# Finer-grained first projection in attention, and a rescheduled second layer norm (statistics, deviation, shift, normalise) across the Vector, GpSimd and Scalar engines, with separate handling of the last graphs

A Trainium2 kernel in raw Bass, reviewed for correctness before it was run.

## The reference

~~~python
import numpy as np
import jax
import jax.numpy as jnp
def _softmax(x, axis=-1):
    return jax.nn.softmax(x, axis=axis)
def _gelu(x):
    return jax.nn.gelu(x, approximate=True)
def _silu(x):
    return jax.nn.silu(x)
def _sigmoid(x):
    return jax.nn.sigmoid(x)
def _layernorm(x, axis=-1, eps=1e-05):
    m = jnp.mean(x, axis=axis, keepdims=True)
    v = jnp.var(x, axis=axis, keepdims=True)
    return (x - m) / jnp.sqrt(v + eps)
def _scatter_add(tgt, idx, src, axis=0):
    return tgt.at[idx].add(src)
def _segment_sum(src, seg, n):
    return jax.ops.segment_sum(src, seg, n)
kernel_name = 'mk_adj_resnorm_d2_adj_r2_b9aadf'
def setup_inputs(seed: int=0):
    np.random.seed(seed)
    _w = jnp.asarray
    def _rec_inputs():
        import jax
        import jax.numpy as jnp
        _gk = jax.random.key(seed)
        x = 7.22e-05 + 1 * jax.random.normal(jax.random.fold_in(_gk, 1), (16, 512, 256), jnp.float32)
        _a = jax.random.bernoulli(jax.random.fold_in(_gk, 2), 0.00390625, (16, 512, 512))
        _a = jnp.logical_or(_a, jnp.swapaxes(_a, -1, -2))
        _a = jnp.logical_or(_a, jnp.eye(512, dtype=bool))
        _af = _a.astype(jnp.float32)
        _af = _af * jax.random.uniform(jax.random.fold_in(_gk, 3), (16, 512, 512), jnp.float32, 0.05, 1)
        adj = _af
        return (x, adj)
    x, adj = _rec_inputs()
    def _L0_gnn_setup():
        import jax, jax.numpy as jnp
        import numpy as np
        key = jax.random.key(seed)
        k1, k2, k3 = jax.random.split(key, 3)
        B, N, F, D = (8, 1024, 256, 256)
        x = jax.random.normal(k1, (B, N, F), dtype=jnp.float32)
        a = jax.random.uniform(k2, (B, N, N), dtype=jnp.float32)
        kernel = jax.random.normal(k3, (F, D), dtype=jnp.float32) * (1.0 / np.sqrt(F))
        return {'x': x, 'a': a, 'kernel': kernel}
    _L0_gnn_all = _L0_gnn_setup()
    _L0_gnn_in = {k: v for k, v in _L0_gnn_all.items() if k in ('kernel',)}
    del _L0_gnn_all
    def _L1_gnn_setup():
        import jax, jax.numpy as jnp
        import numpy as np
        B, N, D = (8, 1024, 256)
        key = jax.random.key(seed)
        ks = jax.random.split(key, 8)
        scale = 0.5 / np.sqrt(D)
        x = jax.random.normal(ks[0], (B, N, D), dtype=jnp.float32)
        adj = jax.random.uniform(ks[1], (B, N, N), dtype=jnp.float32)
        Wq_w = jax.random.normal(ks[2], (D, D), dtype=jnp.float32) * scale
        Wk_w = jax.random.normal(ks[3], (D, D), dtype=jnp.float32) * scale
        Wv_w = jax.random.normal(ks[4], (D, D), dtype=jnp.float32) * scale
        Wq_b = jnp.zeros((D,), dtype=jnp.float32)
        Wk_b = jnp.zeros((D,), dtype=jnp.float32)
        Wv_b = jnp.zeros((D,), dtype=jnp.float32)
        return {'x': x, 'adj': adj, 'Wq_w': Wq_w, 'Wq_b': Wq_b, 'Wk_w': Wk_w, 'Wk_b': Wk_b, 'Wv_w': Wv_w, 'Wv_b': Wv_b}
    _L1_gnn_all = _L1_gnn_setup()
    _L1_gnn_in = {k: v for k, v in _L1_gnn_all.items() if k in ('Wq_w', 'Wq_b', 'Wk_w', 'Wk_b', 'Wv_w', 'Wv_b')}
    del _L1_gnn_all
    return {'x': x, 'adj': adj, 'L0_gnn_kernel': _L0_gnn_in['kernel'], 'L1_gnn_Wq_w': _L1_gnn_in['Wq_w'], 'L1_gnn_Wq_b': _L1_gnn_in['Wq_b'], 'L1_gnn_Wk_w': _L1_gnn_in['Wk_w'], 'L1_gnn_Wk_b': _L1_gnn_in['Wk_b'], 'L1_gnn_Wv_w': _L1_gnn_in['Wv_w'], 'L1_gnn_Wv_b': _L1_gnn_in['Wv_b']}
def reference(x, adj, L0_gnn_kernel, L1_gnn_Wq_w, L1_gnn_Wq_b, L1_gnn_Wk_w, L1_gnn_Wk_b, L1_gnn_Wv_w, L1_gnn_Wv_b):
    import jax
    import jax.numpy as jnp
    def _L0_gnn_ref(x, a, kernel):
        import jax, jax.numpy as jnp
        import numpy as np
        t = jnp.einsum('bnm,bmf->bnf', a, x)
        out = jnp.einsum('bnf,fd->bnd', t, kernel)
        out = jax.nn.relu(out)
        mask = (jnp.sum((x != 0).astype(jnp.float32), axis=-1, keepdims=True) > 0).astype(jnp.float32)
        return out * mask
    def _L1_gnn_ref(x, adj, Wq_w, Wq_b, Wk_w, Wk_b, Wv_w, Wv_b):
        import jax, jax.numpy as jnp
        import numpy as np
        B, N, D = (8, 1024, 256)
        query = jnp.einsum('bnd,od->bno', x, Wq_w) + Wq_b
        keyt = jnp.einsum('bnd,od->bno', x, Wk_w) + Wk_b
        value = jnp.einsum('bnd,od->bno', x, Wv_w) + Wv_b
        weight = jnp.einsum('bqd,bkd->bqk', query, keyt)
        weight = adj * jnp.exp(weight)
        weight = weight / jnp.sum(weight, axis=2, keepdims=True)
        return jnp.einsum('bqk,bkd->bqd', weight, value)
    x = _layernorm(x + _L0_gnn_ref(x, adj, L0_gnn_kernel), axis=-1)
    x = _layernorm(x + _L1_gnn_ref(x, adj, L1_gnn_Wq_w, L1_gnn_Wq_b, L1_gnn_Wk_w, L1_gnn_Wk_b, L1_gnn_Wv_w, L1_gnn_Wv_b), axis=-1)
    return x
_drawn_inputs = setup_inputs
def setup_inputs(seed=0):
    import zlib
    import numpy as np
    out = dict(_drawn_inputs(seed))
    spreads = {'L1_gnn_Wq_b': (0.0, 0.1), 'L1_gnn_Wk_b': (0.0, 0.1), 'L1_gnn_Wv_b': (0.0, 0.1)}
    factors = {}
    for name, (base, spread) in spreads.items():
        noise = np.random.default_rng([zlib.crc32(name.encode()), seed]).standard_normal(out[name].shape)
        drawn = base * np.exp(spread * noise) if base else spread * noise
        out[name] = jnp.asarray(drawn.astype(out[name].dtype))
    for name, factor in factors.items():
        out[name] = (out[name] * factor).astype(out[name].dtype)
    return out
~~~

## The kernel before

This version passed the check below.

~~~python
import concourse.bass as bass
from concourse import mybir
from contextlib import ExitStack
P = 128
GRAPHS = 16
NODES = 512
FEATURES = 256
BLOCKS = NODES // P
CHUNKS = FEATURES // P
HALF = NODES // 2
VCOLS = FEATURES + 2
BANK = 512
EPS = 1e-5
def build(nc, x, adj_t, w0, wq_bq, wk, wv_t, bq_rep, bk_col, bv_rep, identity, out):
    f32, f32r = mybir.dt.float32, mybir.dt.float32r
    ALU, ACT, AX = mybir.AluOpType, mybir.ActivationFunctionType, mybir.AxisListType
    with ExitStack() as ctx:
        def sbuf(name, shape, dtype=f32):
            return ctx.enter_context(nc.sbuf_tensor(name, shape, dtype))
        def sem(name):
            return ctx.enter_context(nc.semaphore(name))
        adj = sbuf("adj", [P, 2, BLOCKS, NODES])
        xin = sbuf("xin", [P, 2, BLOCKS, FEATURES])
        adj_h = sbuf("adj_h", [P, BLOCKS, NODES], f32r)
        adj_l = sbuf("adj_l", [P, BLOCKS, NODES], f32r)
        x_h = sbuf("x_h", [P, BLOCKS, FEATURES], f32r)
        x_l = sbuf("x_l", [P, BLOCKS, FEATURES], f32r)
        t_h = sbuf("t_h", [P, 2, CHUNKS, HALF], f32r)
        t_l = sbuf("t_l", [P, 2, CHUNKS, HALF], f32r)
        r = sbuf("r", [P, BLOCKS, FEATURES])
        x1 = sbuf("x1", [P, BLOCKS, FEATURES])
        x1b = sbuf("x1b", [P, BLOCKS, FEATURES])
        x1t_h = sbuf("x1t_h", [P, CHUNKS, NODES], f32r)
        x1t_l = sbuf("x1t_l", [P, CHUNKS, NODES], f32r)
        y_h = sbuf("y_h", [P, CHUNKS, NODES], f32r)
        y_l = sbuf("y_l", [P, CHUNKS, NODES], f32r)
        v_h = sbuf("v_h", [P, BLOCKS, VCOLS], f32r)
        v_l = sbuf("v_l", [P, BLOCKS, VCOLS], f32r)
        c_key = sbuf("c_key", [P, BLOCKS])
        expo = sbuf("expo", [P, BLOCKS, NODES])
        wgt = sbuf("wgt", [P, BLOCKS, NODES])
        wgt_h = sbuf("wgt_h", [P, BLOCKS, NODES], f32r)
        wgt_l = sbuf("wgt_l", [P, BLOCKS, NODES], f32r)
        u = sbuf("u", [P, BLOCKS, FEATURES])
        yout = sbuf("yout", [P, 2, BLOCKS, FEATURES])
        xmax = sbuf("xmax", [P, BLOCKS])
        mask = sbuf("mask", [P, BLOCKS])
        neg_half = sbuf("neg_half", [P, BLOCKS])
        stats1 = sbuf("stats1", [P, BLOCKS, 6])
        mv1 = sbuf("mv1", [P, BLOCKS, 2])
        var1 = sbuf("var1", [P, BLOCKS])
        rstd1 = sbuf("rstd1", [P, BLOCKS])
        mrstd1 = sbuf("mrstd1", [P, BLOCKS])
        shift1 = sbuf("shift1", [P, BLOCKS])
        rsum = sbuf("rsum", [P, BLOCKS])
        stats2 = sbuf("stats2", [P, BLOCKS, 6])
        mv2 = sbuf("mv2", [P, BLOCKS, 2])
        var2 = sbuf("var2", [P, BLOCKS])
        rstd2 = sbuf("rstd2", [P, BLOCKS])
        shift2 = sbuf("shift2", [P, BLOCKS])
        ident = sbuf("ident", [P, P])
        w0_f = sbuf("w0_f", [P, CHUNKS, FEATURES])
        w0_h = sbuf("w0_h", [P, CHUNKS, FEATURES], f32r)
        w0_l = sbuf("w0_l", [P, CHUNKS, FEATURES], f32r)
        wq_f = sbuf("wq_f", [P, CHUNKS, VCOLS])
        wk_f = sbuf("wk_f", [P, CHUNKS, FEATURES])
        wv_f = sbuf("wv_f", [P, CHUNKS, VCOLS])
        wv_h = sbuf("wv_h", [P, CHUNKS, VCOLS], f32r)
        wv_l = sbuf("wv_l", [P, CHUNKS, VCOLS], f32r)
        wqk_h = sbuf("wqk_h", [P, CHUNKS, FEATURES], f32r)
        wqk_l = sbuf("wqk_l", [P, CHUNKS, FEATURES], f32r)
        bqr = sbuf("bqr", [P, CHUNKS, P])
        bkc = sbuf("bkc", [P, CHUNKS])
        bv = sbuf("bv", [P, FEATURES])
        y_bias = sbuf("y_bias", [P, CHUNKS])
        bqbk = sbuf("bqbk", [P, 1])
        psum = ctx.enter_context(nc.psum_tensor("psum", [P, 8, BANK], f32))
        Y_BANK = [0, 1]
        V_BANK = 2
        S_BANK = [6, 7, 0, 1]
        T_BANK = [2, 3]
        O_BANK = [4, 5]
        X1T_BANK = [4, 5]
        Q_BANK = [6, 7, 3, 2]
        FOLD_BANK = [0, 1]
        BIAS_BANK = 6
        x_in = [sem("x_in0"), sem("x_in1")]
        adj_in = [sem("adj_in0"), sem("adj_in1")]
        adj0_in = [sem(f"adj0_in{k}") for k in range(BLOCKS)]
        stored = [sem("stored0"), sem("stored1")]
        last_stored = [sem("last_stored0"), sem("last_stored1")]
        w0_in, wk_in, wq_in, wv_in, bv_in, id_in = (
            sem(n) for n in ("w0_in", "wk_in", "wq_in", "wv_in", "bv_in", "id_in"))
        bk_in, bqr_in = sem("bk_in"), sem("bqr_in")
        const_set, w0h_out, w0l_out = sem("const_set"), sem("w0h_out"), sem("w0l_out")
        fold_mm, bias_mm, bias_out = sem("fold_mm"), sem("bias_mm"), sem("bias_out")
        wqkh_out, wqkl_out = sem("wqkh_out"), sem("wqkl_out")
        wvc_out, wvh_out, wvl_out = sem("wvc_out"), sem("wvh_out"), sem("wvl_out")
        xh_out, xl_out = sem("xh_out"), sem("xl_out")
        adjh_out, adjl_out = sem("adjh_out"), sem("adjl_out")
        t_mm, th_out, tl_out = sem("t_mm"), sem("th_out"), sem("tl_out")
        o_mm, r_out = sem("o_mm"), sem("r_out")
        mask_max, mask_out = sem("mask_max"), sem("mask_out")
        mv1_out, var1_out = sem("mv1_out"), sem("var1_out")
        rstd1_out, mrstd1_out = sem("rstd1_out"), sem("mrstd1_out")
        shift1_out, x1_out, x1_out_act = sem("shift1_out"), sem("x1_out"), sem("x1_out_act")
        x1b_out = sem("x1b_out")
        x1t_mm, x1th_out, x1tl_out = sem("x1t_mm"), sem("x1th_out"), sem("x1tl_out")
        y_mm, yh_out, yl_out = sem("y_mm"), sem("yh_out"), sem("yl_out")
        v_mm, vh_out, vl_out = sem("v_mm"), sem("vh_out"), sem("vl_out")
        c_out = sem("c_out")
        s_mm, exp_out = sem("s_mm"), sem("exp_out")
        wgt_out, wgth_out, wgtl_out = sem("wgt_out"), sem("wgth_out"), sem("wgtl_out")
        q_mm, rsum_out, u_out = sem("q_mm"), sem("rsum_out"), sem("u_out")
        mv2_out, var2_out, rstd2_out, shift2_out = sem("mv2_out"), sem("var2_out"), sem("rstd2_out"), sem("shift2_out")
        norm_out = sem("norm_out")
        def reach(engine, semaphore, i, m, each, nth):
            value = m * each + nth
            if isinstance(i, int):
                if i * each + value > 0:
                    engine.wait_ge(semaphore, i * each + value)
            else:
                engine.wait_ge(semaphore, i * each + value)
        def reach_dma(engine, by_parity, i, m, earlier=0):
            value = 16 * (m // 2 + 1 - earlier)
            if isinstance(i, int):
                if 8 * i + value > 0:
                    engine.wait_ge(by_parity[m % 2], 8 * i + value)
            else:
                engine.wait_ge(by_parity[m % 2], i * 8 + value)
        def exists(i, m):
            return not isinstance(i, int) or 0 <= i + m < GRAPHS
        def is_first(i, m):
            return isinstance(i, int) and i + m == 0
        def is_last(i, m):
            return isinstance(i, int) and i + m == GRAPHS - 1
        def each_turn(engine, turn):
            for b in range(-1, 2):
                turn(0, b)
            with engine.Fori(1, GRAPHS // 2 - 1) as pair:
                for m in range(2):
                    turn(pair * 2, m)
            for b in range(GRAPHS - 2, GRAPHS + 1):
                turn(0, b)
        def graph(dram, i, m):
            return dram[bass.ds(i + m, 1), :, :].rearrange("g p n -> (g p) n")
        def passes(high, low, moving_high, moving_low):
            return ((high, moving_high), (high, moving_low), (low, moving_high))
        def low_last(high, low, moving_high, moving_low):
            return ([(high, mv, c) for c in range(CHUNKS) for mv in (moving_high, moving_low)]
                    + [(low, moving_high, c) for c in range(CHUNKS)])
        block = ctx.enter_context(nc.Block())
        @block.sync
        def _(sp):
            def load_x(i, m):
                sp.dma_start(xin[:, m % 2].rearrange("p k f -> p (k f)"), graph(x, i, m)).then_inc(x_in[m % 2], 16)
            def store_pair(pair):
                cols = slice(2 * pair * FEATURES, 2 * (pair + 1) * FEATURES)
                sp.dma_start(out[GRAPHS - 1, :, cols],
                             yout[:, (GRAPHS - 1) % 2, 2 * pair:2 * pair + 2, :].rearrange("p k f -> p (k f)")
                             ).then_inc(last_stored[pair], 16)
            def load_adj(i, m):
                sp.dma_start(adj[:, m % 2].rearrange("p k n -> p (k n)"), graph(adj_t, i, m)).then_inc(adj_in[m % 2], 16)
            load_x(0, 0)
            for k in range(BLOCKS):
                sp.dma_start(adj[:, 0, k, :], adj_t[0, :, k * NODES:(k + 1) * NODES]).then_inc(adj0_in[k], 16)
            for tile, dram, loaded in ((w0_f, w0, w0_in), (wk_f, wk, wk_in), (wq_f, wq_bq, wq_in), (wv_f, wv_t, wv_in)):
                sp.dma_start(tile[:, :, :].rearrange("p k f -> p (k f)"), dram).then_inc(loaded, 16)
            sp.dma_start(ident[:, :], identity).then_inc(id_in, 16)
            sp.dma_start(bkc[:, :], bk_col).then_inc(bk_in, 16)
            sp.dma_start(bqr[:, :, :].rearrange("p k f -> p (k f)"), bq_rep).then_inc(bqr_in, 16)
            sp.dma_start(bv[:, :], bv_rep).then_inc(bv_in, 16)
            load_x(0, 1)
            load_adj(0, 1)
            def turn(i, m):
                if exists(i, m) and exists(i, m + 2):
                    reach(sp, r_out, i, m, 2, 2)
                    load_x(i, m + 2)
                if exists(i, m - 1):
                    if is_last(i, m - 1):
                        sp.wait_ge(norm_out, 2 * GRAPHS)
                        store_pair(1)
                    else:
                        reach(sp, norm_out, i, m - 1, 2, 2)
                        sp.dma_start(graph(out, i, m - 1), yout[:, (m - 1) % 2].rearrange("p k f -> p (k f)")
                                     ).then_inc(stored[(m - 1) % 2], 16)
                if exists(i, m) and exists(i, m + 2):
                    reach(sp, wgt_out, i, m, 4, 4)
                    load_adj(i, m + 2)
                if is_last(i, m):
                    sp.wait_ge(norm_out, 2 * GRAPHS - 1)
                    store_pair(0)
            each_turn(sp, turn)
            sp.wait_ge(stored[0], 16 * GRAPHS // 2)
            sp.wait_ge(stored[1], 16 * (GRAPHS // 2 - 1))
            for pair in range(2):
                sp.wait_ge(last_stored[pair], 16)
        @block.tensor
        def _(pe):
            def fold_weights():
                pe.wait_ge(wk_in, 16)
                pe.wait_ge(wq_in, 16)
                for c in range(CHUNKS):
                    for o in range(CHUNKS):
                        last = nc.tensor.matmul(psum[:, FOLD_BANK[c], 0:VCOLS], wk_f[:, o, c * P:(c + 1) * P],
                                                wq_f[:, o, :], start=(o == 0), stop=(o == CHUNKS - 1))
                last.then_inc(fold_mm, 1)
            def fold_biases():
                pe.wait_ge(bk_in, 16)
                pe.wait_ge(bqr_in, 16)
                for c in range(CHUNKS):
                    for o in range(CHUNKS):
                        nc.tensor.matmul(psum[:, BIAS_BANK, c:c + 1], wq_f[:, o, c * P:(c + 1) * P], bkc[:, o:o + 1],
                                         start=(o == 0), stop=(o == CHUNKS - 1))
                for o in range(CHUNKS):
                    last = nc.tensor.matmul(psum[:, BIAS_BANK, CHUNKS:CHUNKS + 1], bqr[:, o, :], bkc[:, o:o + 1],
                                            start=(o == 0), stop=(o == CHUNKS - 1))
                last.then_inc(bias_mm, 1)
            def make_y(i, m):
                reach(pe, x1th_out, i, m, 2, 2)
                for fo in range(CHUNKS):
                    bank = psum[:, Y_BANK[fo], :]
                    cols = slice(fo * P, (fo + 1) * P)
                    for n, (w, mv) in enumerate(((wqk_h, x1t_h), (wqk_l, x1t_h), (wqk_h, x1t_l))):
                        if fo == 0 and n == 2:
                            reach(pe, x1tl_out, i, m, 2, 2)
                        for c in range(CHUNKS):
                            last = nc.tensor.matmul(bank, w[:, c, cols], mv[:, c, :], start=(n == 0 and c == 0),
                                                    stop=(n == 2 and c == CHUNKS - 1))
                    last.then_inc(y_mm, 1)
            def make_v(i, m):
                reach(pe, u_out, i, m - 1, 4, 4)
                for k in range(BLOCKS):
                    rows = slice(k * P, (k + 1) * P)
                    for n, (st, mv, c) in enumerate(low_last(x1t_h, x1t_l, wv_h, wv_l)):
                        last = nc.tensor.matmul(psum[:, V_BANK + k, 0:VCOLS], st[:, c, rows], mv[:, c, :],
                                                start=(n == 0), stop=(n == 3 * CHUNKS - 1))
                    if k % 2:
                        last.then_inc(v_mm, 1)
            def make_scores(i, m):
                reach(pe, yh_out, i, m, 2, 2)
                reach(pe, yl_out, i, m, 2, 2)
                for k in range(BLOCKS):
                    rows = slice(k * P, (k + 1) * P)
                    for n, (st, mv, c) in enumerate(low_last(y_h, y_l, x1t_h, x1t_l)):
                        last = nc.tensor.matmul(psum[:, S_BANK[k], :], st[:, c, rows], mv[:, c, :],
                                                start=(n == 0), stop=(n == 3 * CHUNKS - 1))
                    last.then_inc(s_mm, 1)
            def make_t(i, m):
                reach(pe, xh_out, i, m, 1, 1)
                reach(pe, xl_out, i, m, 1, 1)
                reach(pe, vl_out, i, m - 1, 2, 2)
                for half in range(2):
                    nodes = slice(half * HALF, (half + 1) * HALF)
                    for f in range(CHUNKS):
                        cols = slice(f * P, (f + 1) * P)
                        for k in range(BLOCKS):
                            if half == 0 and f == 0:
                                reach(pe, adjh_out, i, m, 4, k + 1)
                                reach(pe, adjl_out, i, m, 4, k + 1)
                            for n, (st, mv) in enumerate(passes(x_h, x_l, adj_h, adj_l)):
                                last = nc.tensor.matmul(psum[:, T_BANK[half], f * HALF:(f + 1) * HALF],
                                                        st[:, k, cols], mv[:, k, nodes],
                                                        start=(k == 0 and n == 0), stop=(k == BLOCKS - 1 and n == 2))
                    last.then_inc(t_mm, 1)
            def make_o(i, m):
                for half in range(2):
                    reach(pe, th_out, i, m, 2, half + 1)
                    for k in range(2):
                        rows = slice(k * P, (k + 1) * P)
                        for n, (st, mv, c) in enumerate(low_last(t_h, t_l, w0_h, w0_l)):
                            if k == 0 and n == 2 * CHUNKS:
                                reach(pe, tl_out, i, m, 2, half + 1)
                            last = nc.tensor.matmul(psum[:, O_BANK[half], k * FEATURES:(k + 1) * FEATURES],
                                                    st[:, half, c, rows], mv[:, c, :],
                                                    start=(n == 0), stop=(n == 3 * CHUNKS - 1))
                    last.then_inc(o_mm, 1)
            def make_attention(i, m, q):
                if q == 0:
                    reach(pe, vh_out, i, m, 2, 2)
                    reach(pe, vl_out, i, m, 2, 2)
                rows = slice(q * P, (q + 1) * P)
                for k in range(BLOCKS):
                    if q == 0:
                        reach(pe, wgth_out, i, m, 4, k + 1)
                        reach(pe, wgtl_out, i, m, 4, k + 1)
                    for n, (st, mv) in enumerate(passes(wgt_h, wgt_l, v_h, v_l)):
                        last = nc.tensor.matmul(psum[:, Q_BANK[q], 0:VCOLS], st[:, k, rows], mv[:, k, :],
                                                start=(k == 0 and n == 0), stop=(k == BLOCKS - 1 and n == 2))
                last.then_inc(q_mm, 1)
            def make_x1t(i, m):
                for k in range(BLOCKS):
                    if k % 2 == 0:
                        reach(pe, x1_out, i, m, 2, k // 2 + 1)
                    else:
                        reach(pe, x1_out_act, i, m, 2, k // 2 + 1)
                    for c in range(CHUNKS):
                        last = nc.tensor.transpose(psum[:, X1T_BANK[c], k * P:(k + 1) * P],
                                                   x1[:, k, c * P:(c + 1) * P], ident[:, :])
                last.then_inc(x1t_mm, 1)
            def turn(i, m):
                if exists(i, m):
                    if is_first(i, m):
                        pe.wait_ge(wqkh_out, 1)
                        pe.wait_ge(wqkl_out, 1)
                    make_y(i, m)
                    if is_first(i, m):
                        pe.wait_ge(wvh_out, 1)
                        pe.wait_ge(wvl_out, 1)
                    make_v(i, m)
                    make_scores(i, m)
                if exists(i, m + 1):
                    make_t(i, m + 1)
                    if is_first(i, m + 1):
                        pe.wait_ge(w0h_out, 1)
                        pe.wait_ge(w0l_out, 1)
                    make_o(i, m + 1)
                    if is_first(i, m + 1):
                        fold_weights()
                if exists(i, m):
                    for q in range(3):
                        make_attention(i, m, q)
                if exists(i, m + 1):
                    if is_first(i, m + 1):
                        pe.wait_ge(id_in, 16)
                    make_x1t(i, m + 1)
                    if is_first(i, m + 1):
                        fold_biases()
                if exists(i, m):
                    make_attention(i, m, 3)
            each_turn(pe, turn)
        @block.scalar
        def _(act):
            flat = lambda t: t[:, :, :].rearrange("p a b -> p (a b)")
            nc.scalar.preload_act_table(ACT.Exp)
            def split_x(i, m):
                reach_dma(act, x_in, i, m)
                nc.scalar.activation(flat(x_h), xin[:, m % 2].rearrange("p k f -> p (k f)"), ACT.Copy).then_inc(xh_out, 1)
            def split_adj(i, m, k):
                if is_first(i, m):
                    act.wait_ge(adj0_in[k], 16)
                elif k == 0:
                    reach_dma(act, adj_in, i, m, earlier=(m + 1) % 2)
                nc.scalar.activation(adj_h[:, k, :], adj[:, m % 2, k, :], ACT.Copy).then_inc(adjh_out, 1)
            split_x(0, 0)
            def normalise(i, m, pair):
                reach(act, shift2_out, i, m, 2, pair + 1)
                if pair == 0:
                    reach_dma(act, stored, i, m - 2)
                for k in (2 * pair, 2 * pair + 1):
                    last = nc.scalar.activation(yout[:, m % 2, k, :], u[:, k, :], ACT.Identity,
                                                bias=shift2[:, k:k + 1], scale=rstd2[:, k:k + 1])
                last.then_inc(norm_out, 1)
            def turn(i, m):
                now, after = exists(i, m), exists(i, m + 1)
                if after:
                    split_adj(i, m + 1, 0)
                    split_adj(i, m + 1, 1)
                for fo in range(CHUNKS):
                    if now:
                        if is_first(i, m) and fo == 0:
                            act.wait_ge(bias_out, 1)
                        reach(act, y_mm, i, m, 2, fo + 1)
                        nc.scalar.activation(y_h[:, fo, :], psum[:, Y_BANK[fo], :], ACT.Identity,
                                             bias=y_bias[:, fo:fo + 1]).then_inc(yh_out, 1)
                    if after:
                        split_adj(i, m + 1, 2 + fo)
                if is_first(i, m + 1):
                    act.wait_ge(w0_in, 16)
                    nc.scalar.activation(flat(w0_h), flat(w0_f), ACT.Copy).then_inc(w0h_out, 1)
                if now:
                    for pair in range(2):
                        reach(act, v_mm, i, m, 2, pair + 1)
                        nc.scalar.activation(v_h[:, 2 * pair:2 * pair + 2, 0:FEATURES],
                                             psum[:, V_BANK + 2 * pair:V_BANK + 2 * pair + 2, 0:FEATURES],
                                             ACT.Copy).then_inc(vh_out, 1)
                if exists(i, m - 1):
                    if not is_last(i, m - 1):
                        normalise(i, m - 1, 0)
                    normalise(i, m - 1, 1)
                def split_weights(k):
                    reach(act, wgt_out, i, m, 4, k + 1)
                    nc.scalar.activation(wgt_h[:, k, :], wgt[:, k, :], ACT.Copy).then_inc(wgth_out, 1)
                if now:
                    reach(act, c_out, i, m, 1, 1)
                    for k in range(BLOCKS):
                        reach(act, s_mm, i, m, 4, k + 1)
                        nc.scalar.activation(expo[:, k, :], psum[:, S_BANK[k], :], ACT.Exp,
                                             bias=c_key[:, k:k + 1]).then_inc(exp_out, 1)
                        if k:
                            split_weights(k - 1)
                    split_weights(BLOCKS - 1)
                if after:
                    for half in range(2):
                        reach(act, t_mm, i, m + 1, 2, half + 1)
                        nc.scalar.activation(t_h[:, half].rearrange("p c n -> p (c n)"), psum[:, T_BANK[half], :],
                                             ACT.Copy).then_inc(th_out, 1)
                if exists(i, m + 2) and exists(i, m + 1):
                    split_x(i, m + 2)
                if after:
                    for half in range(2):
                        k = 2 * half + 1
                        reach(act, shift1_out, i, m + 1, 2, half + 1)
                        nc.scalar.activation(x1[:, k, :], r[:, k, :], ACT.Identity, bias=shift1[:, k:k + 1],
                                             scale=mrstd1[:, k:k + 1]).then_inc(x1_out_act, 1)
                if is_first(i, m + 1):
                    act.wait_ge(fold_mm, 1)
                    nc.scalar.activation(wqk_h[:, :, :], psum[:, 0:2, 0:FEATURES], ACT.Copy).then_inc(wqkh_out, 1)
                    act.wait_ge(wvc_out, 1)
                    nc.scalar.activation(flat(wv_h), flat(wv_f), ACT.Copy).then_inc(wvh_out, 1)
                if after:
                    reach(act, x1t_mm, i, m + 1, 1, 1)
                    for c in range(CHUNKS):
                        nc.scalar.activation(x1t_h[:, c, :], psum[:, X1T_BANK[c], :], ACT.Copy).then_inc(x1th_out, 1)
                if is_last(i, m):
                    normalise(i, m, 0)
            each_turn(act, turn)
        @block.vector
        def _(dve):
            flat = lambda t: t[:, :, :].rearrange("p a b -> p (a b)")
            as32 = lambda ap: ap.bitcast(f32)
            nc.vector.memset(neg_half[:, :], -0.5).then_inc(const_set, 1)
            nc.vector.memset(as32(v_h[:, :, FEATURES:FEATURES + 1]), 1.0)
            nc.vector.memset(as32(v_h[:, :, FEATURES + 1:VCOLS]), 0.0)
            nc.vector.memset(as32(v_l[:, :, FEATURES:VCOLS]), 0.0)
            def find_mask(i, m):
                reach_dma(dve, x_in, i, m)
                nc.vector.tensor_reduce(xmax[:, :], xin[:, m % 2], AX.X, ALU.max,
                                        apply_absolute_value=True).then_inc(mask_max, 1)
                reach(dve, mask_max, i, m, 1, 1)
                nc.vector.tensor_scalar(mask[:, :], xmax[:, :], 0.0, None, ALU.is_gt).then_inc(mask_out, 1)
            def add_attention(i, m, queries):
                for q in queries:
                    reach(dve, q_mm, i, m, 4, q + 1)
                    nc.vector.reciprocal(rsum[:, q:q + 1], psum[:, Q_BANK[q], FEATURES:FEATURES + 1]).then_inc(rsum_out, 1)
                if queries[0] == 0:
                    reach(dve, x1b_out, i, m, 1, 1)
                for q in queries:
                    reach(dve, rsum_out, i, m, 4, q + 1)
                    nc.vector.scalar_tensor_tensor(u[:, q, :], psum[:, Q_BANK[q], 0:FEATURES], rsum[:, q:q + 1],
                                                   x1b[:, q, :], ALU.mult, ALU.add).then_inc(u_out, 1)
            def sum_statistics(i, m, queries):
                for q in queries:
                    reach(dve, u_out, i, m, 4, q + 1)
                    nc.vector.bn_stats(stats2[:, q, :], u[:, q, :])
            def find_variance(i, m, pair):
                blocks = slice(2 * pair, 2 * pair + 2)
                dve.drain()
                for q in (2 * pair, 2 * pair + 1):
                    last = nc.vector.bn_aggr(mv2[:, q, :], stats2[:, q, :])
                last.then_inc(mv2_out, 1)
                reach(dve, mv2_out, i, m, 2, pair + 1)
                nc.vector.tensor_scalar(var2[:, blocks], mv2[:, blocks, 1], EPS, None, ALU.add).then_inc(var2_out, 1)
            def find_shift(i, m, pair):
                blocks = slice(2 * pair, 2 * pair + 2)
                reach(dve, rstd2_out, i, m, 2, pair + 1)
                nc.vector.scalar_tensor_tensor(shift2[:, blocks], mv2[:, blocks, 0], -1.0, rstd2[:, blocks],
                                               ALU.mult, ALU.mult).then_inc(shift2_out, 1)
            def turn(i, m):
                now, after = exists(i, m), exists(i, m + 1)
                if exists(i, m - 1):
                    for queries in (((2,), (3,)) if is_last(i, m - 1) else ((2, 3),)):
                        add_attention(i, m - 1, queries)
                        sum_statistics(i, m - 1, queries)
                    find_variance(i, m - 1, 1)
                if is_first(i, m + 1):
                    for k in range(BLOCKS):
                        dve.wait_ge(adjh_out, k + 1)
                        nc.vector.tensor_tensor(adj_l[:, k, :], adj[:, 0, k, :], as32(adj_h[:, k, :]),
                                                ALU.subtract).then_inc(adjl_out, 1)
                for fo in range(CHUNKS):
                    if now:
                        reach(dve, yh_out, i, m, 2, fo + 1)
                        nc.vector.scalar_tensor_tensor(y_l[:, fo, :], psum[:, Y_BANK[fo], :], y_bias[:, fo:fo + 1],
                                                       as32(y_h[:, fo, :]), ALU.add, ALU.subtract).then_inc(yl_out, 1)
                    if fo == 0 and exists(i, m - 1):
                        if not is_last(i, m - 1):
                            find_shift(i, m - 1, 0)
                        find_shift(i, m - 1, 1)
                if now:
                    for pair in range(2):
                        reach(dve, vh_out, i, m, 2, pair + 1)
                        if pair == 1:
                            nc.vector.tensor_scalar(c_key[:, :], psum[:, V_BANK:V_BANK + BLOCKS, FEATURES],
                                                    bqbk[:, 0:1], None, ALU.add).then_inc(c_out, 1)
                        nc.vector.tensor_tensor(v_l[:, 2 * pair:2 * pair + 2, 0:FEATURES],
                                                psum[:, V_BANK + 2 * pair:V_BANK + 2 * pair + 2, 0:FEATURES],
                                                as32(v_h[:, 2 * pair:2 * pair + 2, 0:FEATURES]),
                                                ALU.subtract).then_inc(vl_out, 1)
                if after:
                    find_mask(i, m + 1)
                def split_weights(k):
                    reach(dve, wgth_out, i, m, 4, k + 1)
                    nc.vector.tensor_tensor(wgt_l[:, k, :], wgt[:, k, :], as32(wgt_h[:, k, :]),
                                            ALU.subtract).then_inc(wgtl_out, 1)
                if now:
                    for k in range(BLOCKS):
                        reach(dve, exp_out, i, m, 4, k + 1)
                        nc.vector.tensor_tensor(wgt[:, k, :], expo[:, k, :], adj[:, m % 2, k, :],
                                                ALU.mult).then_inc(wgt_out, 1)
                        if k:
                            split_weights(k - 1)
                    split_weights(BLOCKS - 1)
                if after:
                    for half in range(2):
                        reach(dve, th_out, i, m + 1, 2, half + 1)
                        nc.vector.tensor_tensor(t_l[:, half].rearrange("p c n -> p (c n)"), psum[:, T_BANK[half], :],
                                                as32(t_h[:, half].rearrange("p c n -> p (c n)")),
                                                ALU.subtract).then_inc(tl_out, 1)
                    for half in range(2):
                        blocks = slice(2 * half, 2 * half + 2)
                        reach(dve, o_mm, i, m + 1, 2, half + 1)
                        nc.vector.scalar_tensor_tensor(r[:, blocks, :].rearrange("p k f -> p (k f)"),
                                                       psum[:, O_BANK[half], :], 0.0,
                                                       xin[:, (m + 1) % 2, blocks, :].rearrange("p k f -> p (k f)"),
                                                       ALU.max, ALU.add).then_inc(r_out, 1)
                        reach(dve, r_out, i, m + 1, 2, half + 1)
                        for k in (2 * half, 2 * half + 1):
                            nc.vector.bn_stats(stats1[:, k, :], r[:, k, :])
                        dve.drain()
                        for k in (2 * half, 2 * half + 1):
                            last = nc.vector.bn_aggr(mv1[:, k, :], stats1[:, k, :])
                        last.then_inc(mv1_out, 1)
                        reach(dve, mv1_out, i, m + 1, 2, half + 1)
                        nc.vector.tensor_scalar(var1[:, blocks], mv1[:, blocks, 1], EPS, None, ALU.add).then_inc(var1_out, 1)
                    reach(dve, mask_out, i, m + 1, 1, 1)
                    reach(dve, x1b_out, i, m, 1, 1)
                    for half in range(2):
                        blocks = slice(2 * half, 2 * half + 2)
                        reach(dve, rstd1_out, i, m + 1, 2, half + 1)
                        nc.vector.tensor_tensor(mrstd1[:, blocks], rstd1[:, blocks], mask[:, blocks],
                                                ALU.mult).then_inc(mrstd1_out, 1)
                        reach(dve, mrstd1_out, i, m + 1, 2, half + 1)
                        k = 2 * half
                        nc.vector.scalar_tensor_tensor(shift1[:, k + 1:k + 2], mv1[:, k + 1, 0:1], -1.0,
                                                       mrstd1[:, k + 1:k + 2], ALU.mult, ALU.mult).then_inc(shift1_out, 1)
                        nc.vector.tensor_scalar(x1[:, k, :], r[:, k, :], mv1[:, k, 0:1], mrstd1[:, k:k + 1],
                                                ALU.subtract, ALU.mult).then_inc(x1_out, 1)
                if now:
                    add_attention(i, m, (0, 1))
                if is_first(i, m + 1):
                    dve.wait_ge(wqkh_out, 1)
                    nc.vector.tensor_tensor(wqk_l[:, :, :], psum[:, 0:2, 0:FEATURES], as32(wqk_h[:, :, :]),
                                            ALU.subtract).then_inc(wqkl_out, 1)
                    dve.wait_ge(wv_in, 16)
                    nc.vector.tensor_copy(wv_f[:, :, FEATURES], psum[:, 0:2, FEATURES]).then_inc(wvc_out, 1)
                if after:
                    for c in range(CHUNKS):
                        reach(dve, x1th_out, i, m + 1, 2, c + 1)
                        nc.vector.tensor_tensor(x1t_l[:, c, :], psum[:, X1T_BANK[c], :], as32(x1t_h[:, c, :]),
                                                ALU.subtract).then_inc(x1tl_out, 1)
                if now:
                    sum_statistics(i, m, (0, 1))
                    find_variance(i, m, 0)
                if is_last(i, m):
                    find_shift(i, m, 0)
                if is_first(i, m + 1):
                    dve.wait_ge(bias_mm, 1)
                    nc.vector.tensor_copy(bqbk[:, :], psum[:, BIAS_BANK, CHUNKS:CHUNKS + 1])
                    nc.vector.tensor_copy(y_bias[:, :], psum[:, BIAS_BANK, 0:CHUNKS]).then_inc(bias_out, 1)
            each_turn(dve, turn)
        @block.gpsimd
        def _(pool):
            flat = lambda t: t[:, :, :].rearrange("p a b -> p (a b)")
            as32 = lambda ap: ap.bitcast(f32)
            def split_x(i, m):
                reach(pool, xh_out, i, m, 1, 1)
                nc.gpsimd.tensor_tensor(flat(x_l), xin[:, m % 2].rearrange("p k f -> p (k f)"), as32(flat(x_h)),
                                        ALU.subtract).then_inc(xl_out, 1)
            def find_deviation(i, m, pair):
                blocks = slice(2 * pair, 2 * pair + 2)
                reach(pool, var2_out, i, m, 2, pair + 1)
                nc.gpsimd.tensor_tensor(rstd2[:, blocks], var2[:, blocks], neg_half[:, blocks],
                                        ALU.pow).then_inc(rstd2_out, 1)
            split_x(0, 0)
            pool.wait_ge(w0h_out, 1)
            nc.gpsimd.tensor_tensor(flat(w0_l), flat(w0_f), as32(flat(w0_h)), ALU.subtract).then_inc(w0l_out, 1)
            pool.wait_ge(const_set, 1)
            def turn(i, m):
                if exists(i, m - 1):
                    find_deviation(i, m - 1, 1)
                if exists(i, m + 1) and not is_first(i, m + 1):
                    for k in range(BLOCKS):
                        reach(pool, adjh_out, i, m + 1, 4, k + 1)
                        nc.gpsimd.tensor_tensor(adj_l[:, k, :], adj[:, (m + 1) % 2, k, :], as32(adj_h[:, k, :]),
                                                ALU.subtract).then_inc(adjl_out, 1)
                if exists(i, m):
                    if is_first(i, m):
                        pool.wait_ge(bv_in, 16)
                    reach(pool, x1_out, i, m, 2, 2)
                    reach(pool, x1_out_act, i, m, 2, 2)
                    nc.gpsimd.tensor_tensor(x1b[:, :, :], x1[:, :, :],
                                            bv[:, :].unsqueeze(1).to_broadcast([P, BLOCKS, FEATURES]),
                                            ALU.add).then_inc(x1b_out, 1)
                if exists(i, m + 1):
                    for half in range(2):
                        blocks = slice(2 * half, 2 * half + 2)
                        reach(pool, var1_out, i, m + 1, 2, half + 1)
                        nc.gpsimd.tensor_tensor(rstd1[:, blocks], var1[:, blocks], neg_half[:, blocks],
                                                ALU.pow).then_inc(rstd1_out, 1)
                if is_first(i, m + 1):
                    pool.wait_ge(wvh_out, 1)
                    nc.gpsimd.tensor_tensor(flat(wv_l), flat(wv_f), as32(flat(wv_h)), ALU.subtract).then_inc(wvl_out, 1)
                if exists(i, m + 2) and exists(i, m + 1):
                    split_x(i, m + 2)
                if exists(i, m):
                    find_deviation(i, m, 0)
            each_turn(pool, turn)
def kernel(x, adj, L0_gnn_kernel, L1_gnn_Wq_w, L1_gnn_Wq_b, L1_gnn_Wk_w, L1_gnn_Wk_b, L1_gnn_Wv_w, L1_gnn_Wv_b):
    import numpy as np
    import concourse.bacc as bacc
    from concourse import mybir as mb
    from concourse.bass_utils import run_bass_kernel_spmd
    def by_partition(a):
        a = np.asarray(a)
        *lead, rows, n = a.shape
        a = a.reshape(*lead, rows // P, P, n)
        return np.ascontiguousarray(np.moveaxis(a, -3, -2).reshape(*lead, P, rows // P * n))
    wv_t = np.asarray(L1_gnn_Wv_w).T
    wv_t = np.concatenate([wv_t, np.zeros((FEATURES, VCOLS - FEATURES), wv_t.dtype)], axis=1)
    bq = np.asarray(L1_gnn_Wq_b)[:, None]
    wq_bq = np.concatenate([np.asarray(L1_gnn_Wq_w), bq, np.zeros_like(bq)], axis=1)
    ins = {
        "x": by_partition(x),
        "adj_t": by_partition(np.swapaxes(np.asarray(adj), 1, 2)),
        "w0": by_partition(L0_gnn_kernel),
        "wq_bq": by_partition(wq_bq),
        "wk": by_partition(L1_gnn_Wk_w),
        "wv_t": by_partition(wv_t),
        "bq_rep": by_partition(np.repeat(bq, P, axis=1)),
        "bk_col": by_partition(np.asarray(L1_gnn_Wk_b)[:, None]),
        "bv_rep": np.ascontiguousarray(np.repeat(np.asarray(L1_gnn_Wv_b)[None, :], P, axis=0)),
        "identity": np.eye(P, dtype=np.float32),
    }
    nc = bacc.Bacc("TRN2", target_bir_lowering=False, num_devices=1)
    args = [nc.dram_tensor(f"in_{n}", a.shape, mb.dt.from_np(a.dtype), kind="ExternalInput").ap() for n, a in ins.items()]
    out = nc.dram_tensor("out", (GRAPHS, P, BLOCKS * FEATURES), mb.dt.float32, kind="ExternalOutput").ap()
    build(nc, *args, out)
    got = run_bass_kernel_spmd(nc, [{f"in_{n}": a for n, a in ins.items()}], core_ids=[0]).results[0]["out"]
    return np.ascontiguousarray(
        got.reshape(GRAPHS, P, BLOCKS, FEATURES).transpose(0, 2, 1, 3).reshape(GRAPHS, NODES, FEATURES))
~~~

## The change

The change lets the Y projection start as soon as the first half of the transposed x1 has been split, by ordering its matmuls chunk by chunk and waiting per chunk. It also moves the second layer norm's statistics out of the tail of each turn into the next turn, where they are finished between the two halves of the Y low-part computation and one drain serves both block pairs. In the last graph's turn the Scalar engine postpones graph 14's normalisation until the exponentials and weight splits of graph 15 are issued, so that the final attention starts earlier. The last graph keeps a shorter path of its own for its final statistics.

~~~diff
--- before.py
+++ after.py
@@ -216,18 +216,18 @@
                     last = nc.tensor.matmul(psum[:, BIAS_BANK, CHUNKS:CHUNKS + 1], bqr[:, o, :], bkc[:, o:o + 1],
                                             start=(o == 0), stop=(o == CHUNKS - 1))
                 last.then_inc(bias_mm, 1)
             def make_y(i, m):
-                reach(pe, x1th_out, i, m, 2, 2)
+                order = ([(w, x1t_h, c) for c in range(CHUNKS) for w in (wqk_h, wqk_l)]
+                         + [(wqk_h, x1t_l, c) for c in range(CHUNKS)])
                 for fo in range(CHUNKS):
-                    bank = psum[:, Y_BANK[fo], :]
-                    cols = slice(fo * P, (fo + 1) * P)
-                    for n, (w, mv) in enumerate(((wqk_h, x1t_h), (wqk_l, x1t_h), (wqk_h, x1t_l))):
-                        if fo == 0 and n == 2:
-                            reach(pe, x1tl_out, i, m, 2, 2)
-                        for c in range(CHUNKS):
-                            last = nc.tensor.matmul(bank, w[:, c, cols], mv[:, c, :], start=(n == 0 and c == 0),
-                                                    stop=(n == 2 and c == CHUNKS - 1))
+                    for n, (w, mv, c) in enumerate(order):
+                        if fo == 0 and n % 2 == 0 and n < 2 * CHUNKS:
+                            reach(pe, x1th_out, i, m, 2, c + 1)
+                        if fo == 0 and n >= 2 * CHUNKS:
+                            reach(pe, x1tl_out, i, m, 2, c + 1)
+                        last = nc.tensor.matmul(psum[:, Y_BANK[fo], :], w[:, c, fo * P:(fo + 1) * P], mv[:, c, :],
+                                                start=(n == 0), stop=(n == len(order) - 1))
                     last.then_inc(y_mm, 1)
             def make_v(i, m):
                 reach(pe, u_out, i, m - 1, 4, 4)
                 for k in range(BLOCKS):
@@ -373,9 +373,9 @@
                         reach(act, v_mm, i, m, 2, pair + 1)
                         nc.scalar.activation(v_h[:, 2 * pair:2 * pair + 2, 0:FEATURES],
                                              psum[:, V_BANK + 2 * pair:V_BANK + 2 * pair + 2, 0:FEATURES],
                                              ACT.Copy).then_inc(vh_out, 1)
-                if exists(i, m - 1):
+                if exists(i, m - 1) and not is_last(i, m):
                     if not is_last(i, m - 1):
                         normalise(i, m - 1, 0)
                     normalise(i, m - 1, 1)
                 def split_weights(k):
@@ -412,8 +412,10 @@
                     reach(act, x1t_mm, i, m + 1, 1, 1)
                     for c in range(CHUNKS):
                         nc.scalar.activation(x1t_h[:, c, :], psum[:, X1T_BANK[c], :], ACT.Copy).then_inc(x1th_out, 1)
                 if is_last(i, m):
+                    normalise(i, m - 1, 0)
+                    normalise(i, m - 1, 1)
                     normalise(i, m, 0)
             each_turn(act, turn)
         @block.vector
         def _(dve):
@@ -442,28 +444,35 @@
             def sum_statistics(i, m, queries):
                 for q in queries:
                     reach(dve, u_out, i, m, 4, q + 1)
                     nc.vector.bn_stats(stats2[:, q, :], u[:, q, :])
-            def find_variance(i, m, pair):
-                blocks = slice(2 * pair, 2 * pair + 2)
+            def find_variances(i, m, pairs):
                 dve.drain()
-                for q in (2 * pair, 2 * pair + 1):
-                    last = nc.vector.bn_aggr(mv2[:, q, :], stats2[:, q, :])
-                last.then_inc(mv2_out, 1)
-                reach(dve, mv2_out, i, m, 2, pair + 1)
-                nc.vector.tensor_scalar(var2[:, blocks], mv2[:, blocks, 1], EPS, None, ALU.add).then_inc(var2_out, 1)
+                for pair in pairs:
+                    for q in (2 * pair, 2 * pair + 1):
+                        last = nc.vector.bn_aggr(mv2[:, q, :], stats2[:, q, :])
+                    last.then_inc(mv2_out, 1)
+                for pair in pairs:
+                    blocks = slice(2 * pair, 2 * pair + 2)
+                    reach(dve, mv2_out, i, m, 2, pair + 1)
+                    nc.vector.tensor_scalar(var2[:, blocks], mv2[:, blocks, 1], EPS, None, ALU.add).then_inc(var2_out, 1)
             def find_shift(i, m, pair):
                 blocks = slice(2 * pair, 2 * pair + 2)
                 reach(dve, rstd2_out, i, m, 2, pair + 1)
                 nc.vector.scalar_tensor_tensor(shift2[:, blocks], mv2[:, blocks, 0], -1.0, rstd2[:, blocks],
                                                ALU.mult, ALU.mult).then_inc(shift2_out, 1)
             def turn(i, m):
                 now, after = exists(i, m), exists(i, m + 1)
                 if exists(i, m - 1):
-                    for queries in (((2,), (3,)) if is_last(i, m - 1) else ((2, 3),)):
-                        add_attention(i, m - 1, queries)
-                        sum_statistics(i, m - 1, queries)
-                    find_variance(i, m - 1, 1)
+                    if is_last(i, m - 1):
+                        for q in (2, 3):
+                            add_attention(i, m - 1, (q,))
+                            sum_statistics(i, m - 1, (q,))
+                        find_variances(i, m - 1, (1,))
+                        find_shift(i, m - 1, 1)
+                    else:
+                        add_attention(i, m - 1, (2, 3))
+                        sum_statistics(i, m - 1, (0, 1))
                 if is_first(i, m + 1):
                     for k in range(BLOCKS):
                         dve.wait_ge(adjh_out, k + 1)
                         nc.vector.tensor_tensor(adj_l[:, k, :], adj[:, 0, k, :], as32(adj_h[:, k, :]),
@@ -472,12 +481,15 @@
                     if now:
                         reach(dve, yh_out, i, m, 2, fo + 1)
                         nc.vector.scalar_tensor_tensor(y_l[:, fo, :], psum[:, Y_BANK[fo], :], y_bias[:, fo:fo + 1],
                                                        as32(y_h[:, fo, :]), ALU.add, ALU.subtract).then_inc(yl_out, 1)
-                    if fo == 0 and exists(i, m - 1):
-                        if not is_last(i, m - 1):
+                    if exists(i, m - 1) and not is_last(i, m - 1):
+                        if fo == 0:
+                            sum_statistics(i, m - 1, (2, 3))
+                            find_variances(i, m - 1, (0, 1))
+                        else:
                             find_shift(i, m - 1, 0)
-                        find_shift(i, m - 1, 1)
+                            find_shift(i, m - 1, 1)
                 if now:
                     for pair in range(2):
                         reach(dve, vh_out, i, m, 2, pair + 1)
                         if pair == 1:
@@ -548,12 +560,11 @@
                     for c in range(CHUNKS):
                         reach(dve, x1th_out, i, m + 1, 2, c + 1)
                         nc.vector.tensor_tensor(x1t_l[:, c, :], psum[:, X1T_BANK[c], :], as32(x1t_h[:, c, :]),
                                                 ALU.subtract).then_inc(x1tl_out, 1)
-                if now:
+                if is_last(i, m):
                     sum_statistics(i, m, (0, 1))
-                    find_variance(i, m, 0)
-                if is_last(i, m):
+                    find_variances(i, m, (0,))
                     find_shift(i, m, 0)
                 if is_first(i, m + 1):
                     dve.wait_ge(bias_mm, 1)
                     nc.vector.tensor_copy(bqbk[:, :], psum[:, BIAS_BANK, CHUNKS:CHUNKS + 1])
@@ -577,8 +588,10 @@
             nc.gpsimd.tensor_tensor(flat(w0_l), flat(w0_f), as32(flat(w0_h)), ALU.subtract).then_inc(w0l_out, 1)
             pool.wait_ge(const_set, 1)
             def turn(i, m):
                 if exists(i, m - 1):
+                    if not is_last(i, m - 1):
+                        find_deviation(i, m - 1, 0)
                     find_deviation(i, m - 1, 1)
                 if exists(i, m + 1) and not is_first(i, m + 1):
                     for k in range(BLOCKS):
                         reach(pool, adjh_out, i, m + 1, 4, k + 1)
@@ -602,9 +615,9 @@
                     pool.wait_ge(wvh_out, 1)
                     nc.gpsimd.tensor_tensor(flat(wv_l), flat(wv_f), as32(flat(wv_h)), ALU.subtract).then_inc(wvl_out, 1)
                 if exists(i, m + 2) and exists(i, m + 1):
                     split_x(i, m + 2)
-                if exists(i, m):
+                if is_last(i, m):
                     find_deviation(i, m, 0)
             each_turn(pool, turn)
 def kernel(x, adj, L0_gnn_kernel, L1_gnn_Wq_w, L1_gnn_Wq_b, L1_gnn_Wk_w, L1_gnn_Wk_b, L1_gnn_Wv_w, L1_gnn_Wv_b):
     import numpy as np
~~~

## The check

The check is the build for the chip, then a run in the instruction-level simulator with its race detector on. The run must end, and the outputs must be finite and agree with the reference within bounds. The ways it can end:

A. it passes
B. a data race: two accesses to the same memory (SBUF, PSUM or DRAM) that nothing orders, a PSUM bank conflict among them
C. a semaphore race: a wait that different increments can meet, or an increment or clear that is not ordered with a wait and can change what the wait sees
D. deadlock or hang: instructions wait on each other for ever, whether the build finds the cycle, the simulator stops, or the run times out
E. NaN or inf turns up in an output or on the way
F. wrong values: finite, but they differ from the reference by more than the check allows
G. a read of memory that was never written or still holds another tile's data, or an access out of bounds
H. the build refuses the kernel: no space, an operand or instruction that the hardware rules do not allow, or a check of the builder such as low-precision accumulation
I. the chip stops the program with an error

## The review, before the run

Let g = i + m. Turns run from g = -1 to 16. The loop covers g = 2..13, where `is_last` is always false.

**make_y.**
- `order` has six entries. The `x1th_out` waits fall at n = 0 and 2 with values 1 and 2. The `x1tl_out` waits fall at n = 4 and 5, also with 1 and 2. `start` and `stop` sit on n = 0 and 5.
- For g = 0, bank 0 or 1 could still be under the Vector engine's `wvc_out` copy, which PE does not wait for directly. ACT waits `wvc_out` before its first `x1t_h` write, so `x1th_out >= 1` already covers it.
- For later graphs, banks 0 and 1 held scores. PE's `wgth_out` waits in the previous attention cover those reads.
- Both `x1tl_out` waits are met before `make_v` writes banks 4 and 5. Safe.

**Counts.**
- For graphs 0..14, `mv2_out`, `var2_out`, `rstd2_out` and `shift2_out` each rise by two in turn g+1, pair 0 before pair 1.
- Graph 15 gives pair 0 in turn 15 and pair 1 in turn 16, matching `find_deviation` on the pool.
- `norm_out` rises in graph order: 14's two and 15's first at the end of turn 15, then 15's second in turn 16. SP's waits of 30, 31 and 32 agree. Safe.

**Deadlock.**
- Pool opens turn g waiting on `var2_out` of g-1. The Vector engine produces that after `y_l[0]`, which needs `yh_out` from ACT.
- ACT needs `y_mm` and the adjacency load. None of these needs a later pool instruction in turn g.
- `find_shift` then needs only the two pool pows. No cycle.

**stats2, mv2, var2, x1b.**
- `dve.drain()` still precedes `bn_aggr`.
- `var2` is rewritten only after `find_shift` waited `rstd2_out`.
- Pool's `x1b` overwrite still follows `find_deviation(i, m - 1, 1)`, hence the reads in `add_attention(i, m - 1, (2, 3))`. Safe.

**u, shift2, rstd2 against the Scalar engine: least trusted.** All three have one buffer. ACT reads them in `nc.scalar.activation(yout[:, m % 2, k, :], u[:, k, :], ...)`. The Vector engine writes the next graph's `u[:, 0:2]` in `add_attention(i, m, (0, 1))` and never waits on `norm_out`; only SP does.

In an ordinary turn the order is indirect. ACT issues `normalise(g-1)` before the exponentials. Then `wgth_out(g)` leads to PE, `q_mm(g)` and the Vector write. That chain holds for g up to 14.

In turn 15 the guard `and not is_last(i, m)` skips that place. `normalise(i, m - 1, 0)` and `normalise(i, m - 1, 1)` now follow `split_weights(BLOCKS - 1)`. ACT therefore signals `wgth_out` = 64 first and reads graph 14's `u` afterwards.

PE finishes its first attention block only after `wgth_out` and `wgtl_out` = 64. `q_mm` reaches 61 and 62, and the Vector engine overwrites `u[:, 0, :]` and `u[:, 1, :]` with graph 15. Its waits there are `q_mm`, `rsum_out` and `x1b_out`. `x1b_out(15)` depends on ACT only through `x1_out_act`, from turn 14. None of them follows the moved reads.

The same hole covers three more writes:
- `find_deviation(15, 0)` on the pool writes `rstd2[:, 0:2]`.
- `find_shift(15, 0)` writes `shift2[:, 0:2]`.
- `add_attention(15, (2,))` in turn 16 writes `u[:, 2]`.

Each is a write after read across engines with no semaphore between. By time the reads probably win. Four 256-column activations take about 2.3 µs, with block 0 read first. The Vector write must wait for the last `wgt_l` split and two attention blocks of twelve matmuls each. Values would likely be right, but a detector that asks for ordering has none to find.

**yout.** `normalise(14, 0)` waits `stored[0]` at 112 and `normalise(15, 0)` waits `stored[1]` at 112. Both are reachable.

**Numerics and build.** The products are the same and only their accumulation order changes. No new shapes, dtypes or unwritten reads appear. Register waits with negative offsets already existed.

Chances: A 13, B 80, C 2, D 2, E 0.5, F 1.5, G 0.5, H 0.4, I 0.1.
Forecast: B.

## The result

The version failed with a data race.

~~~text
RaceCondition: Single-core race (core 0)
WRITE(u) without proper synchronization with prior op READ(u) which is Activation instruction #428, but this WRITE is only synchronized with Activation instructions through #427.
Prior Instruction I-1927 : ACT Activation wait:S[stored0]>=112 out=[dt.float32@yout_set:[[2048, 128], [1, 256]]] in=[dt.float32@u_set:[[1024, 128], [1, 256]], dt.float32@shift2_set:[[4, 128], [1, 1]], dt.float32@rstd2_set:[[4, 128], [1, 1]], 0] func=ActivationFunctionType.Identity 
Current Instruction I-2630 : DVE TensorScalarPtr wait:S[rsum_out]>=61 out=[dt.float32@u_set:[[1024, 128], [1, 256]]] in=[dt.float32@psum_set+3072:[[4096, 128], [1, 256]], dt.float32@rsum_set:[[4, 128], [1, 1]], dt.float32@x1b_set:[[1024, 128], [1, 256]]] op0=AluOpType.mult reverse0=False op1=AluOpType.add reverse1=False apply_transpose=False is_tensor_scalar_addr=False is_scalar_tensor_tensor=True is_tensor_tensor_scan=False negate_second_output=False  update:S[u_out]++1
~~~

## The repair

A later version passed the same check. Against the failing version:

~~~diff
--- before.py
+++ after.py
@@ -548,6 +548,8 @@
                                                        mrstd1[:, k + 1:k + 2], ALU.mult, ALU.mult).then_inc(shift1_out, 1)
                         nc.vector.tensor_scalar(x1[:, k, :], r[:, k, :], mv1[:, k, 0:1], mrstd1[:, k:k + 1],
                                                 ALU.subtract, ALU.mult).then_inc(x1_out, 1)
+                if is_last(i, m):
+                    dve.wait_ge(norm_out, 2 * (GRAPHS - 1))
                 if now:
                     add_attention(i, m, (0, 1))
                 if is_first(i, m + 1):
~~~

## Why

The fault is the move of graph 14's normalisation on the Scalar engine. In turn 15 the guard `if exists(i, m - 1) and not is_last(i, m):` skips its old place. The lines `normalise(i, m - 1, 0)` and `normalise(i, m - 1, 1)` now stand at the end of the turn, behind `split_weights(BLOCKS - 1)`. They read `u`, `shift2` and `rstd2`, which have one buffer each.

The kernel never made the Vector engine wait for those reads directly. The order came through a chain:
- ACT normalised graph g-1.
- ACT then issued the weight splits of graph g, which raise `wgth_out`.
- PE waited on `wgth_out` and raised `q_mm`.
- The Vector engine waited on `q_mm`, raised and awaited `rsum_out`, and wrote `u`.

The chain covers whatever ACT did before its last `wgth_out` increment. In turn 15 the reads come after that increment, so it no longer covers them.

The message fits this to the instruction. `stored0` ≥ 112 is 16 × (12 // 2 + 1), the wait in `normalise(i, m - 1, 0)` for graph 14. `rsum_out` ≥ 61 is 15 × 4 + 1, the write of `u[:, 0, :]` for graph 15.

The numbers #427 and #428 can be counted from the activations:

| Part | Activations |
|---|---|
| First `split_x` | 1 |
| Turn -1 | 14 |
| Turn 0 | 23 |
| Turns 1 to 13, 27 each | 351 |
| Turn 14 | 26 |
| Turn 15, before the moved calls | 12 |
| Sum | 427 |

With the table preload left out, #427 is the last weight split of graph 15, which takes `wgth_out` to 64. #428 is the first activation of graph 14's normalisation. "Only synchronized with Activation instructions through #427" is exactly the end of the chain.

The report shows one pair of accesses. By the code, later writes for graph 15 were open in the same way:
- The rest of `u` is written in `add_attention`.
- Both halves of `rstd2` are written by `find_deviation` on the pool.
- Both halves of `shift2` are written by `find_shift`.

The repair is `dve.wait_ge(norm_out, 2 * (GRAPHS - 1))` in turn 15, ahead of `add_attention(i, m, (0, 1))`. ACT raises `norm_out` once per pair, in graph order. The value 30 therefore means that both pairs of graph 14 have been normalised.

All later Vector writes of `u` and `shift2` follow the wait in program order. The pool's writes of `rstd2` follow through `var2_out`, which the Vector engine raises for graph 15 only after the wait. One wait thus closes the whole set. It is a real dependency on the reader's completion, so it cures the race and does not merely silence the check.

The new wait closes no cycle. In code order on the Vector engine, `find_shift` for graph 14 and every `wgt_out` increment of graph 15 come before it. So do `c_out` and the Vector steps behind ACT's `y_mm`, `v_mm` and `s_mm` waits, and the store of graph 12 does not depend on the new wait.

The passing run clears the rest of the change as far as this check goes: the new `make_y` order, the merged `find_variances`, the moved statistics, and the pool's `find_deviation` order. None of them is part of the reported pair.

The failing run does not settle whether its values would have been wrong. No timings are printed, so the cost of the added wait is unknown too.

## On a chip

It can do harm on a chip: the Trainium skill's architecture overview says that engines run independently and that unsynchronised access to the same memory is a real hazard. If ACT lags, for instance because its `stored` wait holds it, the Vector engine could put graph 15's `u` under graph 14's normalisation and give wrong output rows without an error. By the code ACT has a head start of the last `wgt_l` split, the rest of the first attention block and the whole second one, so it may seldom happen; nothing shown measures it.

## The review in hindsight

The review was right in letter and place. The deciding step was to ask what orders ACT's reads of `u` against the next graph's writes. It found that only SP waits on `norm_out`, and traced the indirect chain through `wgth_out` and `q_mm`. It then noted that in turn 15 "ACT therefore signals `wgth_out` = 64 first and reads graph 14's `u` afterwards". The message confirms that pair of instructions.

Two details are loose. "The same hole covers three more writes" is short: `u[:, 3]` and the second halves of `rstd2` and `shift2`, written in turn 16, were open as well.

"`x1b_out(15)` depends on ACT only through `x1_out_act`, from turn 14" also leaves something out. The pool first runs `find_deviation` for graph 14, which now follows `y_l[0]` and so ACT's `yh_out` of turn 15. That activation still precedes the moved reads, so the conclusion stands.

## What to carry to other kernels

When an instruction that reads a single-buffered tile is moved later on its engine, find the semaphore that used to prove the read finished before the next write. An indirect proof covers nothing behind the signalling instruction in program order, so moving the reader past that signal removes it without touching any wait. Check the special first and last trips separately, since the steady loop may still be covered. Here a wait by the Vector engine on the reader's own completion semaphore, with the count for the last moved read, closed the gap; with such a wait, check that every other writer of those tiles is ordered behind it and that it closes no cycle.
